# A change to a kernel

A Trainium2 kernel in raw Bass. Each change is traced through the code before it is run; then its result is given, and at the end why.

## The inputs

From the reference program:

~~~python
kernel_name = 'mk_cond_seq_d2_seqx_r2_972a48'
~~~

The reference program's inputs, by name, type and shape:

~~~text
x: float32 [8, 512, 512]
cond_256: float32 [8, 128]
L0_cond_attn_gamma_w: float32 [512, 128]
L0_cond_attn_beta_w: float32 [512, 128]
L0_cond_W_q: float32 [512, 512]
L0_cond_W_k: float32 [512, 512]
L0_cond_W_v: float32 [512, 512]
L0_cond_W_o: float32 [512, 512]
L0_cond_attn_alpha_w: float32 [512, 128]
L0_cond_ffn_gamma_w: float32 [512, 128]
L0_cond_ffn_beta_w: float32 [512, 128]
L0_cond_gate_w: float32 [2048, 512]
L0_cond_hidden_w: float32 [2048, 512]
L0_cond_out_w: float32 [512, 2048]
L0_cond_out_b: float32 [512]
L0_cond_ffn_alpha_w: float32 [512, 128]
L1_cond_norm_w: float32 [512, 128]
L1_cond_up_w: float32 [4096, 512]
L1_cond_down_w: float32 [512, 2048]
~~~

## The kernel

This version passes the check below. Parts that the changes do not touch are left out, as marked.

~~~python
import concourse.bass as bass
from concourse import mybir
from contextlib import ExitStack
B, L, D, HD, NH, DH, CD = 8, 512, 512, 2048, 16, 32, 128
KT = D // 128
JT = HD // 128
GR = NH // 4
UN = 16
# ... lines 9 to 17 stand in the diff
STACK = 12 * 16
JOBS_FIRST = (["Q0", "Q1", "V0", "V2"],
              ["K0", "K1", "V1", "V3"])
JOBS_TILE = (["Q0", "Q1", "Q2", "Q3", "V0", "V2", "O0", "O2"],
             ["K0", "R0", "K1", "R1", "K2", "R2", "K3", "R3", "V1", "V3", "O1", "O3"])
JOBS_LAST = (["Q0", "Q1", "O0", "O2"],
# ... lines 24 to 35 stand in the diff
    ctx = ExitStack()
    with ctx:
        base = (nc.sbuf_base + 63) // 64 * 64
        def place(name, shape, dt, at):
            return nc.alloc_sbuf_tensor_at(name, shape, dt, offset=base + at)
        def sem(name):
            return ctx.enter_context(nc.semaphore(name))
        KB = 1024
        W, H, X, SM = 0, 96 * KB, 144 * KB, 209664
        ident = place("ident", [128, 128], F, SM)
        ones = place("ones", [128, 128], F, SM + 512)
        mods = place("mods", [128, B, 8 * KT], F, SM + 1024)
        bo = place("bo", [128, KT], F, SM + 2048)
        wsum = place("wsum", [128, B], F, SM + 2112)
        negmax = place("negmax", [128, NU], F, SM + 2176)
        sums = place("sums", [128, 2, UN], F, SM + 2432)
        rec = place("rec", [128, UN], F, SM + 2560)
        amax = place("amax", [128, 2, KT], F, SM + 2624)
        ascale = place("ascale", [128, 2, KT], F, SM + 2656)
# ... lines 55 to 61 stand in the diff
        sq = place("sq", [128, 2, L], F, X + 40 * KB)
        ss = place("ss", [128, L], F, X + 44 * KB)
        rdiag = place("rdiag", [128, KT, 128], F, X + 46 * KB)
        wq = place("wq", [128, 2, 3, KT, D], R, W)
        QK = place("QK", [96, 2, 2, 4, L], R, W + 48 * KB)
        wo = place("wo", [128, 2, KT, D], R, W + 80 * KB)
        PT = place("PT", [128, 2, 4, 4, 128], F, H + 16 * KB)
        raw_qk = place("raw_qk", [128, 2, KT * D], F, H + 16 * KB)
        stage = place("stage", [128, 4, L], R, X)
        V = place("V", [128, 4, D], F, X + 8 * KB)
        P = place("P", [128, 4, L], F, X + 16 * KB)
        modraw = place("modraw", [128, MODS, D], F, X + 8 * KB)
        O = place("O", [128, 2, GR, L], R, X + 24 * KB)
        raw_vo = place("raw_vo", [128, 2, KT * D], F, X + 24 * KB)
# ... lines 76 to 79 left out
        up = place("up", [128, 2, 2, 2 * D], R, X)
        act = place("act", [128, 2, L], F, X + 32 * KB)
        ytmp = place("ytmp", [128, L], F, X + 56 * KB)
        rawB = place("rawB", [128, JT, 3 * D], F, W)
        dn = place("dn", [128, 2, 2, D], R, X + 16 * KB)
        hidden = place("hidden", [128, 2, 2, L], R, X + 24 * KB)
        prod = place("prod", [128, 2, L], F, X + 36 * KB)
        rawD2 = place("rawD2", [128, 2, D], F, X + 48 * KB)
        rawC = place("rawC", [128, JT, 2 * D], F, W)
# ... lines 89 to 91 left out
        wdq = place("wdq", [128, JT, D], BF, X + 16 * KB)
        q = place("q", [128, 4, L], BF, X + 36 * KB)
        diag = place("diag", [128, 2, KT, 128], F, X + 40 * KB)
        rawD = place("rawD", [128, 2, D], F, X + 56 * KB)
        fac = place("fac", [128, L], F, X + 58 * KB)
        bank = [ctx.enter_context(nc.psum_tensor(f"bank{i}", [128, 512], F)) for i in range(8)]
        S_BANK, T_BANK, PV_BANK, PJ_BANK = (0, 1, 2), (3, 4), 5, (6, 7)
        G_BANK, U_BANK, Y_BANK, C_BANK, N_BANK = 0, 1, (2, 3, 4, 5), 6, 7
        s_const = sem("s_const")
        s_modld = sem("s_modld")
        s_raw = [sem(f"s_raw{i}") for i in range(4)]
        s_xn = sem("s_xn")
        s_xr = sem("s_xr")
        s_store = sem("s_store")
        s_stk = [sem(f"s_stk{i}") for i in range(2)]
        s_wB = [sem(f"s_wB{i}") for i in range(2)]
        s_wC = [sem(f"s_wC{i}") for i in range(2)]
        s_d2 = sem("s_d2")
        s_dd = [sem(f"s_dd{i}") for i in range(2)]
# ... lines 111 to 118 stand in the diff
        s_xh = sem("s_xh")
        s_hi = sem("s_hi")
        s_lo = sem("s_lo")
        s_mod = sem("s_mod")
        s_modv = sem("s_modv")
        s_wh = sem("s_wh")
        s_wl = sem("s_wl")
        s_S = sem("s_S")
        s_nm = sem("s_nm")
        s_exp = sem("s_exp")
# ... lines 129 to 163 left out
        s_bf = sem("s_bf")
# ... lines 165 to 168 left out
        SCALE = (NH / D) ** 0.5
        EYE = ident[:, :].rearrange("p (o q) -> p o q", o=1).to_broadcast([128, KT, 128])
        def spread(v):
            return v.rearrange("p (c o) -> p c o", o=1).to_broadcast([128, KT, 128])
        def mod(b, which, kt):
            return mods[:, b, which * KT + kt:which * KT + kt + 1]
        def square(eng, T, kt, pool=False):
            if kt == 0:
                at_least(eng, s_xn, 16 * (T + 1))
            if kt >= 2:
                eng.wait_ge(s_ss, 3 * T + kt - 1)
            if pool:
                eng.tensor_tensor(sq[:, kt % 2], xn[:, kt], xn[:, kt], ALU.mult).then_inc(s_sq, 1)
            else:
                eng.activation(sq[:, kt % 2], xn[:, kt], ACT.Square).then_inc(s_sq, 1)
        def add_squares(dve, T, i):
            dve.wait_ge(s_sq, 4 * T + i + 2)
            if i == 0:
                dve.tensor_tensor(ss[:, :], sq[:, 0], sq[:, 1], ALU.add).then_inc(s_ss, 1)
            else:
                dve.wait_ge(s_ss, 3 * T + i)
                dve.tensor_tensor(ss[:, :], ss[:, :], sq[:, i - 1], ALU.add).then_inc(s_ss, 1)
        def norm_sum(pe, T, at):
            pe.wait_ge(s_ss, 3 * T + 3)
            for c in range(KT):
# ... lines 194 to 224 stand in the diff
            act_.wait_ge(s_nb, T + 1)
            act_.activation(ss[:, :], bank[at][:, :], ACT.Copy).then_inc(s_nr, 1)
        def norm_mul(dve, T, kt):
            dve.wait_ge(s_nr, T + 1)
            dve.tensor_tensor(xn[:, kt], xn[:, kt], ss[:, :], ALU.mult).then_inc(s_xm, 1)
        def norm_mod(act_, T, b, gamma, beta, kt):
            act_.wait_ge(s_xm, 4 * T + kt + 1)
            act_.activation(xn[:, kt], xn[:, kt], ACT.Identity, scale=mod(b, gamma, kt),
                            bias=mod(b, beta, kt)).then_inc(s_xh, 1)
        def norm_hi(act_, T, par, kt):
            act_.wait_ge(s_xh, 4 * T + kt + 1)
            act_.activation(h[:, par, 0, kt], xn[:, kt], ACT.Copy).then_inc(s_hi, 1)
        def norm_lo(dve, T, par, kt):
            dve.wait_ge(s_hi, 4 * T + kt + 1)
            dve.tensor_tensor(h[:, par, 1, kt], xn[:, kt], h[:, par, 0, kt],
                              ALU.subtract).then_inc(s_lo, 1)
        def h_ready(pe, T):
            pe.wait_ge(s_hi, 4 * T + 4)
            pe.wait_ge(s_lo, 4 * T + 4)
        def job(jobs, b, name):
            i = 0 if name in jobs[0] else 1
            k = jobs[i].index(name)
# ... lines 247 to 249 left out
        def bank_free(pe, jobs, b, name):
            i, before = job(jobs, b, name)
            at_least(pe, s_pjf[i], before)
            return bank[PJ_BANK[i]], s_pj[i]
        def job_done(eng, jobs, b, name):
            i, before = job(jobs, b, name)
            eng.wait_ge(s_pj[i], before + 1)
            return bank[PJ_BANK[i]], s_pjf[i]
        THREE = ((0, 0), (0, 1), (1, 0))
        def project_qk(pe, jobs, b, g, which, first, last):
            name = "QK"[which] + str(g % 4)
            i, _ = job(jobs, b, name)
            if first == 0:
# ... lines 263 to 270 stand in the diff
            i, _ = job(jobs, b, f"V{tt}")
            to = bank[PJ_BANK[i]]
            if first == 0:
                bank_free(pe, jobs, b, f"V{tt}")
            for k in range(first, last):
                kt, (a, c) = k // 3, THREE[k % 3]
                mm = pe.matmul(to[:, :], h[:, 0, a, kt, 128 * tt:128 * tt + 128], wq[:, c, 2, kt],
                               start=(k == 0), stop=(k == 11))
            if last == 12:
                mm.then_inc(s_pj[i], 1)
# ... lines 281 to 285 left out
        def stage_lo(dve, jobs, b, g, which, count):
            src, free = job_done(dve, jobs, b, "QK"[which] + str(g))
            dve.wait_ge(s_qh, count)
            dve.scalar_tensor_tensor(out=stage[:, 2 * which + 1], in0=src[:, :],
                                     scalar=SCALE if which == 0 else 1.0, in1=stage[:, 2 * which],
                                     op0=ALU.mult, op1=ALU.subtract).then_inc(free, 1)
# ... lines 292 to 297 left out
        def scores(pe, b, n):
# ... lines 299 to 303 left out
            pe.matmul(bank[S_BANK[n % 3]][:, :], QK[:, g % 2, 0, hh, 128 * qt:128 * qt + 128],
                      QK[:, g % 2, 1, hh], start=True, stop=True).then_inc(s_S, 1)
        def neg_max(dve, b, n):
            dve.wait_ge(s_S, NU * b + n + 1)
            dve.reduce_max(negmax[:, n:n + 1], bank[S_BANK[n % 3]][:, :], AX.X,
                           negate=True).then_inc(s_nm, 1)
        def probs(act_, b, n):
# ... lines 311 to 315 left out
            act_.activation(P[:, n % 4], bank[S_BANK[n % 3]][:, :], ACT.Exp, bias=negmax[:, n:n + 1],
                            accum_out=sums[:, n // UN % 2, n % UN:n % UN + 1]).then_inc(s_exp, 1)
        def transpose(pe, b, n):
            pe.wait_ge(s_exp, NU * b + n + 1)
            at_least(pe, (s_evA, s_evV)[n % 2], NU // 2 * b + n // 2)
            for kt in range(4):
                mm = pe.transpose(bank[T_BANK[n % 2]][:, 128 * kt:128 * kt + 128],
                                  P[:, n % 4, 128 * kt:128 * kt + 128], ident[:, :])
            mm.then_inc(s_T, 1)
        def evacuate(eng, b, n):
# ... lines 326 to 329 left out
            src = bank[T_BANK[n % 2]][:, :].rearrange("p (k q) -> p k q", k=4)
# ... lines 331 to 334 left out
        def values(pe, b, k, first=0, last=4):
# ... lines 336 to 344 left out
            for kt in range(first, last):
                for hh in range(4):
                    c = (4 * g + hh) * DH
                    mm = pe.matmul(bank[PV_BANK][32 * hh:32 * hh + 32, 128 * qt:128 * qt + 128],
                                   V[:, kt, c:c + DH], PT[:, k % 2, hh, kt],
                                   start=(kt == 0), stop=(kt == 3))
            if last == 4:
                mm.then_inc(s_PV, 1)
        def sums_to_features(pe, jobs, b, g):
            to, done = bank_free(pe, jobs, b, f"R{g}")
            pe.wait_ge(s_rb, GR * b + g + 1)
            for qt in range(4):
                mm = pe.transpose(to[:, 128 * qt:128 * qt + 128],
                                  Rb[:, qt].rearrange("p h d -> p (h d)"), ident[:, :])
            mm.then_inc(done, 1)
        def group_recip(dve, b, g):
            dve.wait_ge(s_exp, NU * b + UN * (g + 1))
            dve.reciprocal(rec[:, :], sums[:, g % 2]).then_inc(s_rec, 1)
# ... lines 363 to 366 left out
        def group_rx(act_, jobs, b, g):
            src, free = job_done(act_, jobs, b, f"R{g}")
            at_least(act_, s_of, GR * b + g)
            act_.activation(Rx[:, :], src[:, :], ACT.Copy).then_inc(free, 1)
        def group_norm(dve, jobs, b, g):
            i, before = job(jobs, b, f"R{g}")
            dve.wait_ge(s_pjf[i], before + 1)
            dve.wait_ge(s_PV, NU // 4 * b + 4 * (g + 1))
            dve.tensor_tensor(Of[:, :], bank[PV_BANK][:, :], Rx[:, :], ALU.mult).then_inc(s_of, 1)
# ... lines 376 to 382 left out
        def attn_out(pe, jobs, b, m):
# ... lines 384 to 387 left out
            for k in range(12):
                g, (a, c) = k // 3, THREE[k % 3]
                mm = pe.matmul(to[:, :], wo[:, a, g, 128 * m:128 * m + 128], O[:, c, g],
                               start=(k == 0), stop=(k == 11))
            mm.then_inc(done, 1)
        def v_read(act_, jobs, b, tt):
            src, free = job_done(act_, jobs, b, f"V{tt}")
            act_.activation(V[:, tt], src[:, :], ACT.Copy).then_inc(free, 1)
        def pe_A(pe, b, last):
            jobs = JOBS_LAST if last else JOBS_TILE
            for n in range(NU):
                g, u = n // UN, n % UN
                if n >= 3:
# ... lines 401 to 407 stand in the diff
                if n == N_SLOT:
                    pe.wait_ge(s_evV, NU // 2 * b + (n - LAG) // 2)
                    norm_sum(pe, b + 1, T_BANK[1])
                if n == ROWS_SLOT:
                    pe.wait_ge(s_evV, NU // 2 * b + (n - LAG) // 2)
                    norm_rows(pe, b + 1, T_BANK[1])
                first, end = VALUE_PARTS[n % 4]
                if n >= VLAG and first < end:
# ... lines 416 to 425 stand in the diff
                    if max(k, 12) < stop:
                        project_qk(pe, jobs, b, g, 1, max(k, 12) - 12, stop - 12)
            for n in range(NU - LAG, NU):
                transpose(pe, b, n)
                if n < NU - 1:
                    first, end = VALUE_PARTS[(n + LAG) % 4]
                    values(pe, b, NU // 4 - 2, first, end)
                if not last:
                    i = n - (NU - LAG)
# ... lines 435 to 444 left out
        def act_A(act_, b, last):
            jobs = JOBS_LAST if last else JOBS_TILE
            nb, gamma, beta = (0, F_G, F_B) if last else (b + 1, A_G, A_B)
            def stage_k(g, which):
                act_.wait_ge(s_stk[(g + 1) % 2], STACK * (2 * b + (g + 1) // 2 + 1))
                stage_hi(act_, jobs, b, g, which)
            for n in range(NU):
                g, u = n // UN, n % UN
                if n >= 3:
# ... lines 454 to 461 stand in the diff
                    stage_k(g - 1, 1)
                if u == 4 and g > 0:
                    group_rx(act_, jobs, b, g - 1)
                if u == 8 and g > 0:
# ... lines 466 to 477 stand in the diff
            group_rx(act_, jobs, b, 3)
            if not last:
                act_.wait_ge(s_PV, NU // 4 * (b + 1))
                v_read(act_, jobs, b, 0)
            group_hi(act_, b, 3)
            if not last:
                for tt in range(1, 4):
                    v_read(act_, jobs, b, tt)
                for n in range(3):
                    probs(act_, b + 1, n)
        def dve_A(dve, b, last):
            jobs = JOBS_LAST if last else JOBS_TILE
            for n in range(NU):
# ... lines 491 to 493 left out
                if n >= LAG and (n - LAG) % 2 == 1:
                    evacuate(dve, b, n - LAG)
                if u == 0 and g > 0:
                    group_recip(dve, b, g - 1)
                if u == 1 and g > 0:
                    group_repeat(dve, b, g - 1)
                    if g - 1 < 2 or not last:
                        stage_lo(dve, jobs, b, g - 1, 1, 2 * (GR * b + g + 1) + 2)
                if u == 6 and g > 0:
                    group_norm(dve, jobs, b, g - 1)
                if u == 9 and g > 0:
# ... lines 505 to 514 stand in the diff
            group_recip(dve, b, 3)
            group_repeat(dve, b, 3)
            evacuate(dve, b, NU - 1)
            group_norm(dve, jobs, b, 3)
            group_lo(dve, b, 3)
            dve.wait_ge(s_xr, 16 * (b + 1))
            for m in range(KT):
                src, free = job_done(dve, jobs, b, f"O{m}")
                dve.scalar_tensor_tensor(out=xr[:, m], in0=src[:, :], scalar=mod(b, A_A, m),
# ... lines 524 to 536 stand in the diff
            sp.dma_start(flat(xr), x[b]).then_inc(s_xr, 16)
            for g in range(2 if last else GR):
                if g == 2:
                    sp.wait_ge(s_lo, 4 * (b + 2))
                    sp.dma_start(flat(xn), following).then_inc(s_xn, 16)
                i, before = job(jobs, b, f"K{g}")
                sp.wait_ge(s_pjf[i], before + 1)
                stack(sp, g)
            if last:
                sp.wait_ge(s_lo, 4 * (b + 2))
# ... lines 547 to 562 left out
        def split_up_hi(act_, s, j, p, raw, loaded):
            act_.wait_ge(loaded[p], 16 * (j // 2 + 1) if isinstance(j, int) else 8 * j + 16 - 8 * p)
            at_least(act_, s_U, s - 1)
            act_.activation(up[:, p, 0], raw[:, j, 0:2 * D], ACT.Copy).then_inc(s_uh, 1)
        def split_up_lo(dve, s, j, p, raw):
            dve.wait_ge(s_uh, s + 1)
            dve.tensor_tensor(up[:, p, 1], raw[:, j, 0:2 * D], up[:, p, 0],
                              ALU.subtract).then_inc(s_ul, 1)
        def up_product(pe, s, p, par, half, to, done):
            for k in range(12):
                kt, (a, c) = k // 3, THREE[k % 3]
                mm = pe.matmul(bank[to][:, :], up[:, p, a, D * half + 128 * kt:D * half + 128 * kt + 128],
                               h[:, par, c, kt], start=(k == 0), stop=(k == 11))
            mm.then_inc(done, 1)
# ... lines 577 to 584 left out
        def activate(act_, s, p, j0, func):
            act_.wait_ge(s_G, s + 1)
            at_least(act_, s_mul, s if j0 else s - 1)
            act_.activation(act[:, p], bank[G_BANK][:, :], func).then_inc(s_act, 1)
        def out_product(pe, s, p, first, last):
            for ready in (s_dh, s_dl, s_hh, s_hl):
                pe.wait_ge(ready, s + 1)
            for m in range(KT):
                for k, (a, c) in enumerate(THREE):
                    mm = pe.matmul(bank[Y_BANK[m]][:, :], dn[:, p, a, 128 * m:128 * m + 128],
                                   hidden[:, p, c], start=(first and k == 0), stop=(last and k == 2))
            mm.then_inc(s_O, 1)
        def pe_B_step(pe, s, p, par, j0=False, after0=False):
# ... lines 598 to 601 left out
        def act_B_step(act_, s, j, p, j0=False, nxt=None):
# ... lines 603 to 607 left out
            act_.activation(dn[:, p, 0], rawB[:, j, 2 * D:3 * D], ACT.Copy).then_inc(s_dh, 1)
            act_.wait_ge(s_mul, s + 1)
            act_.activation(hidden[:, p, 0], prod[:, p], ACT.Copy).then_inc(s_hh, 1)
        def dve_B_step(dve, s, j, p, nxt=None):
            raw, _, jn = nxt or (rawB, s_wB, j + 1)
            if raw is not None:
                split_up_lo(dve, s + 1, jn, 1 - p, raw)
            dve.wait_ge(s_act, s + 1)
            dve.wait_ge(s_U, s + 1)
            dve.tensor_tensor(prod[:, p], bank[U_BANK][:, :], act[:, p], ALU.mult).then_inc(s_mul, 1)
            dve.wait_ge(s_dh, s + 1)
            dve.tensor_tensor(dn[:, p, 1], rawB[:, j, 2 * D:3 * D], dn[:, p, 0],
                              ALU.subtract).then_inc(s_dl, 1)
            dve.wait_ge(s_hh, s + 1)
# ... lines 622 to 657 stand in the diff
            pe_B_step(pe, s, 0, par, j0=True)
            at_least(pe, s_y, KT * t)
            pe_B_step(pe, s + 1, 1, par, after0=True)
            with pe.Fori(1, 5) as jj:
                for p in range(2):
                    pe_B_step(pe, s + 2 * jj + p, p, par)
            for j in range(10, JT):
                pe_B_step(pe, s + j, j % 2, par)
                norm_pe(pe, T + 1, j)
            out_product(pe, s + JT - 1, 1, False, True)
        def act_B(act_, t, par, nxt, b_next, gamma, beta):
# ... lines 669 to 675 left out
            with act_.Fori(1, 5) as jj:
                for p in range(2):
                    act_B_step(act_, s + 2 * jj + p, 2 * jj + p, p)
            for j in range(10, JT):
                act_B_step(act_, s + j, j, j % 2, nxt=nxt if j == JT - 1 else None)
                norm_act(act_, T + 1, 1 - par, j, b_next, gamma, beta)
        def dve_B(dve, t, par, nxt):
            T, s = B + t, JT * t
            dve_B_step(dve, s, 0, 0)
            dve_B_step(dve, s + 1, 1, 1)
            with dve.Fori(1, 5) as jj:
                for p in range(2):
# ... lines 688 to 694 stand in the diff
                at_least(dve, s_xo, KT * t + m)
                dve.tensor_scalar(ytmp[:, :], bank[Y_BANK[m]][:, :], bo[:, m:m + 1], mod(t, F_A, m),
                                  ALU.add, ALU.mult).then_inc(s_y, 1)
                dve.wait_ge(s_y, KT * t + m + 1)
                dve.tensor_tensor(xr[:, m], xr[:, m], ytmp[:, :], ALU.add).then_inc(s_xo, 1)
        def sp_B(sp, t, following, first=False, last=False):
            T = B + t
            sp.wait_ge(s_store, 16 * T)
            if first:
                for j in range(8, JT):
# ... lines 705 to 713 left out
            sp.wait_ge(s_lo, 4 * (T + 2))
# ... lines 715 to 719 left out
        def down(pe, t, j, slot, first=False, last=False):
# ... lines 721 to 723 left out
            for m in range(KT):
                mm = pe.matmul(bank[Y_BANK[m]][:, :], wdq[:, j, 128 * m:128 * m + 128], q[:, slot],
                               start=first, stop=last)
            mm.then_inc(s_D, 1)
        def pe_C(pe, t, par, prev=True, cur=True, norm=True):
            T, s = 2 * B + t, JT * (B + t)
            if cur:
                h_ready(pe, T)
                gate_up(pe, s, 0, par)
                if not prev:
                    pe.wait_ge(s_ab, B)
                    pe.matmul(bank[C_BANK][:, 0:B], ones[:, :], wsum[:, :], start=True,
                              stop=True).then_inc(s_wm, 1)
            if prev:
                pe.wait_ge(s_am, JT * t)
                for c in range(4):
                    mm = pe.transpose(bank[N_BANK][:, 128 * c:128 * c + 128],
                                      mx[:, 1 - par, 128 * c:128 * c + 128], ident[:, :])
                mm.then_inc(s_mt, 1)
# ... lines 743 to 745 left out
            if prev:
                pe.wait_ge(s_sc, 6 * (t - 1) + 5)
                pe.matmul(bank[C_BANK][:, :], ones[:, :], diag[:, 0].rearrange("p c q -> p (c q)"),
                          start=True, stop=True).then_inc(s_bs, 1)
                pe.wait_ge(s_sc, 6 * (t - 1) + 6)
                pe.matmul(bank[N_BANK][:, :], ones[:, :], diag[:, 1].rearrange("p c q -> p (c q)"),
                          start=True, stop=True).then_inc(s_bf, 1)
            if cur:
                value_up(pe, s + 1, 1, par)
            if prev:
                down(pe, t - 1, 0, 0, first=True)
            def step(j, r):
                if cur:
                    gate_up(pe, s + j, r % 2, par)
                    value_up(pe, s + j, r % 2, par)
                if prev:
                    down(pe, t - 1, j - 1, (r - 1) % 4)
            with pe.Fori(0, 2) as i:
                for r in range(4):
                    step(4 * i + (2 + r), 2 + r)
# ... lines 766 to 772 stand in the diff
                down(pe, t - 1, JT - 1, 3, last=True)
        def act_C(act_, t, par, prev=True, cur=True, norm=True):
            T, s = 2 * B + t, JT * (B + t)
            def step(j, p, j0=False, end=False, jp=None):
                if not cur:
                    return
                if not end:
                    split_up_hi(act_, s + j + 1, j + 1, 1 - p, rawC, s_wC)
                elif norm:
                    split_up_hi(act_, s + j + 1, 0, 1 - p, rawC, s_wC)
# ... lines 783 to 788 left out
            if prev:
                act_.wait_ge(s_bf, t)
                act_.wait_ge(s_y, KT * (B + t - 1))
                act_.activation(fac[:, :], bank[N_BANK][:, :], ACT.Copy).then_inc(s_fc, 1)
            if cur:
                with act_.Fori(0, 2) as i:
                    for r in range(4):
                        step(4 * i + (2 + r), r % 2, jp=hid[:, 4 * i + r])
            for j in range(10, JT):
                step(j, j % 2, end=(j == JT - 1))
                if norm:
                    norm_act(act_, T + 1, 1 - par, j, t + 1, C_G, ZERO)
        def dve_C(dve, t, par, prev=True, cur=True, norm=True):
            T, s = 2 * B + t, JT * (B + t)
            def product(j, p, jp):
# ... lines 804 to 806 left out
                dve.tensor_tensor(to, bank[U_BANK][:, :], act[:, p], ALU.mult).then_inc(s_mul, 1)
# ... lines 808 to 814 left out
            def quantise(j, slot, src, reuse):
                dve.tensor_tensor(src, src, bank[C_BANK][:, :], ALU.mult).then_inc(s_qm, 1)
# ... lines 817 to 819 left out
                dve.tensor_scalar(q[:, slot], src, ROUND, -ROUND, ALU.add, ALU.add).then_inc(s_q, 1)
            def scales():
                n = 6 * (t - 1)
                dve.wait_ge(s_mt, t)
                dve.reduce_max(amax[:, 0], bank[N_BANK][:, :].rearrange("p (c f) -> p c f", c=KT),
# ... lines 825 to 828 left out
                dve.reciprocal(ascale[:, 0], amax[:, 1]).then_inc(s_sc, 1)
                dve.tensor_scalar(afac[:, :], amax[:, 1], wmean[:, 3:4], None, ALU.mult).then_inc(s_sc, 1)
                dve.wait_ge(s_sc, n + 4)
                dve.scalar_tensor_tensor(out=diag[:, 0], in0=EYE, scalar=127.0, in1=spread(ascale[:, 0]),
                                         op0=ALU.mult, op1=ALU.mult).then_inc(s_sc, 1)
                dve.tensor_tensor(diag[:, 1], EYE, spread(afac[:, :]), ALU.mult).then_inc(s_sc, 1)
            def weights_mean():
                dve.wait_ge(s_wm, 1)
                dve.reduce_sum(wmean[:, 0:1], bank[C_BANK][:, 0:B], AX.X).then_inc(s_wc, 1)
                dve.wait_ge(s_wc, 1)
                dve.tensor_scalar(wmean[:, 1:2], wmean[:, 0:1], 1.0 / (D * HD), 1e-5, ALU.mult,
                                  ALU.max).then_inc(s_wc, 1)
                dve.wait_ge(s_wc, 2)
                dve.reciprocal(wmean[:, 2:3], wmean[:, 1:2]).then_inc(s_wc, 1)
                dve.tensor_scalar(wmean[:, 3:4], wmean[:, 1:2], 1.0 / 127, None, ALU.mult).then_inc(s_wc, 1)
                dve.wait_ge(s_wc, 4)
            def weights_quantise(j, p):
                dve.wait_ge(s_dd[p], 16 * (j // 2 + 1) if isinstance(j, int) else 8 * j + 16 - 8 * p)
                w = rawD[:, p]
                dve.tensor_scalar(w, w, wmean[:, 2:3], -1.0, ALU.mult, ALU.max).then_inc(s_wq, 1)
                dve.wait_ge(s_wq, 3 * j + 1)
                dve.tensor_scalar(w, w, 1.0, ROUND, ALU.min, ALU.add).then_inc(s_wq, 1)
                dve.wait_ge(s_wq, 3 * j + 2)
                dve.tensor_scalar(wdq[:, j], w, -ROUND, None, ALU.add).then_inc(s_wq, 1)
            if cur:
                split_up_lo(dve, s + 1, 1, 1, rawC)
            if prev:
# ... lines 856 to 863 left out
            if prev:
# ... lines 865 to 870 left out
            if prev:
# ... lines 872 to 875 left out
            def step(j, r, jp=None, ahead=True, end=False):
                if cur:
                    if not end:
                        split_up_lo(dve, s + j + 1, j + 1, 1 - r % 2, rawC)
                    elif norm:
                        split_up_lo(dve, s + j + 1, 0, 1 - r % 2, rawC)
                    product(j, r % 2, jp)
                if prev and ahead:
                    quantise(j + 2, (r + 2) % 4, hid[:, j], True)
                if not prev:
                    weights_quantise(j, r % 2)
                if cur:
                    maximum(j, r % 2)
            with dve.Fori(0, 2) as i:
                for r in range(4):
# ... lines 891 to 898 stand in the diff
                dve.wait_ge(s_fc, t)
                for m in range(KT):
                    n = KT * (B + t - 1) + m + 1
                    dve.wait_ge(s_xo, n - 1)
                    dve.tensor_tensor(ytmp[:, :], bank[Y_BANK[m]][:, :], fac[:, :],
                                      ALU.mult).then_inc(s_y, 1)
                    dve.wait_ge(s_y, n)
                    dve.tensor_tensor(xr[:, m], xr[:, m], ytmp[:, :], ALU.add).then_inc(s_xo, 1)
        def sp_C(sp, t, prev=True, following=None):
            T = 2 * B + t
            if not prev:
# ... lines 910 to 917 left out
                sp.dma_start(flat(xr), x2[t - 1]).then_inc(s_xr, 16)
            if following is not None:
                sp.wait_ge(s_lo, 4 * (T + 2))
                sp.dma_start(flat(xn), following).then_inc(s_xn, 16)
            if prev:
                sp.wait_ge(s_xo, KT * (B + t))
                sp.dma_start(out[t - 1], flat(xr)).then_inc(s_store, 16)
        block_ = ctx.enter_context(nc.Block())
        @block_.gpsimd
        def _(pool):
            pool.memset(ident[:, :], 0.0).then_inc(s_const, 1)
            pool.memset(ones[:, :], 1.0).then_inc(s_const, 1)
            pool.memset(eps[:, :], EPS).then_inc(s_const, 1)
            pool.memset(mods[:, :, ZERO * KT:], 0.0).then_inc(s_const, 1)
# ... lines 932 to 939 stand in the diff
            sp.dma_start(raw_qk[:, 0], wA[0]).then_inc(s_raw[0], 16)
            sp.dma_start(condT[:, :], cond).then_inc(s_modld, 16)
            sp.dma_start(modraw[:, :, :], modw).then_inc(s_modld, 16)
            sp.dma_start(bo[:, :], outb).then_inc(s_modld, 16)
            sp.dma_start(raw_qk[:, 1], wA[1]).then_inc(s_raw[1], 16)
            sp.dma_start(raw_vo[:, 0], wA[2]).then_inc(s_raw[2], 16)
            sp.dma_start(raw_vo[:, 1], wA[3]).then_inc(s_raw[3], 16)
            sp.wait_ge(s_lo, 4)
            sp.dma_start(flat(xn), x[1]).then_inc(s_xn, 16)
# ... lines 949 to 952 left out
            with sp.Fori(0, B - 2) as b:
# ... lines 954 to 957 left out
            with sp.Fori(1, B - 2) as t:
                sp_B(sp, t, x1[t + 2])
            sp_B(sp, B - 2, x2[0])
            sp_B(sp, B - 1, x2[1], last=True)
            sp_C(sp, 0, prev=False, following=x2[2])
            with sp.Fori(1, B - 2) as t:
                sp_C(sp, t, following=x2[t + 2])
            for t in range(B - 2, B + 1):
                sp_C(sp, t)
            sp.wait_ge(s_store, 16 * 3 * B)
        @block_.tensor
        def _(pe):
            pe.wait_ge(s_const, 5)
            pe.wait_ge(s_modld, 48)
            for m in range(MODS * KT):
                mm = pe.matmul(bank[PJ_BANK[1]][:, B * m:B * m + B],
                               modraw[:, m // KT, 128 * (m % KT):128 * (m % KT) + 128], condT[:, :],
                               start=True, stop=True)
            mm.then_inc(s_mod, 1)
            norm_sum(pe, 0, T_BANK[1])
            norm_rows(pe, 0, T_BANK[1])
            h_ready(pe, 0)
            pe.wait_ge(s_modv, 2)
            for g in range(2):
                for which in range(2):
                    pe.wait_ge(s_wh, which + 1)
# ... lines 984 to 986 left out
                    for k in range(12):
                        kt, (a, c) = k // 3, THREE[k % 3]
                        mm = pe.matmul(to[:, :], wq[:, a, which, kt, 128 * g:128 * g + 128],
                                       h[:, 0, c, kt], start=(k == 0), stop=(k == 11))
                    mm.then_inc(done, 1)
# ... lines 992 to 997 left out
            with pe.Fori(0, B - 1) as b:
                pe_A(pe, b, False)
            pe_A(pe, B - 1, True)
            with pe.Fori(0, B // 2) as i:
                for par in range(2):
                    pe_B(pe, 2 * i + par, par)
            pe_C(pe, 0, 0, prev=False)
            with pe.Fori(0, B // 2 - 1) as i:
                for par in (1, 0):
                    pe_C(pe, 2 * i + (2 - par), par)
            pe_C(pe, B - 1, 1, norm=False)
            pe_C(pe, B, 0, cur=False, norm=False)
        @block_.scalar
        def _(act_):
            act_.wait_ge(s_const, 3)
            square(act_, 0, 0)
            square(act_, 0, 1)
            square(act_, 0, 2)
            square(act_, 0, 3)
            def weights_hi(w):
                act_.wait_ge(s_raw[w], 16)
# ... lines 1019 to 1025 stand in the diff
            for kt in range(KT):
                norm_mod(act_, 0, 0, A_G, A_B, kt)
                norm_hi(act_, 0, 0, kt)
            for w in range(1, 4):
                weights_hi(w)
            for g in range(2):
                for which in range(2):
                    if g == 1:
                        act_.wait_ge(s_stk[0], STACK)
                    stage_hi(act_, JOBS_FIRST, 0, g, which)
# ... lines 1036 to 1039 left out
            with act_.Fori(0, B - 1) as b:
# ... lines 1041 to 1043 left out
            with act_.Fori(0, B // 2 - 1) as i:
# ... lines 1045 to 1048 left out
            act_C(act_, 0, 0, prev=False)
            with act_.Fori(0, B // 2 - 1) as i:
                for par in (1, 0):
                    act_C(act_, 2 * i + (2 - par), par)
            act_C(act_, B - 1, 1, norm=False)
            act_C(act_, B, 0, cur=False, norm=False)
        @block_.vector
        def _(dve):
            for i in range(3):
                add_squares(dve, 0, i)
            dve.wait_ge(s_mod, 1)
            src = bank[PJ_BANK[1]][:, 0:MODS * KT * B].rearrange("p (m b) -> p m b", b=B)
            to = mods[:, :, 0:MODS * KT].rearrange("p b m -> p m b")
            dve.tensor_copy(to[:, 0:C_G * KT], src[:, 0:C_G * KT]).then_inc(s_modv, 1)
            dve.tensor_scalar(to[:, C_G * KT:], src[:, C_G * KT:], 1.0, None, ALU.add).then_inc(s_modv, 1)
            dve.wait_ge(s_modv, 2)
            def weights_lo(w):
                dve.wait_ge(s_wh, w + 1)
                to = wq[:, 1, w] if w < 3 else wo[:, 1]
# ... lines 1068 to 1075 stand in the diff
            for kt in range(KT):
                norm_lo(dve, 0, 0, kt)
            for w in range(1, 4):
                weights_lo(w)
            for g in range(2):
                for which in range(2):
                    stage_lo(dve, JOBS_FIRST, 0, g, which, 2 * g + which + 1)
            for n in range(3):
                neg_max(dve, 0, n)
            with dve.Fori(0, B - 1) as b:
# ... lines 1086 to 1088 left out
            with dve.Fori(0, B // 2 - 1) as i:
# ... lines 1090 to 1093 left out
            dve_C(dve, 0, 0, prev=False)
            with dve.Fori(0, B // 2 - 1) as i:
                for par in (1, 0):
                    dve_C(dve, 2 * i + (2 - par), par)
            dve_C(dve, B - 1, 1, norm=False)
            dve_C(dve, B, 0, cur=False, norm=False)
_INS = ["x", "wA", "wB", "wC", "wD", "modw", "cond", "outb"]
def kernel(**inputs):
# ... lines 1102 to 1106 left out
    def hidden_blocks(w):
        return w.T.reshape(KT, 128, JT, 128).transpose(2, 1, 0, 3).reshape(JT, 128, D)
    g = {k.replace("L0_cond_", "").replace("L1_cond_", "L1_"): np.asarray(v) for k, v in inputs.items()}
    arrays = {
        "x": g["x"].transpose(0, 2, 1).reshape(B, KT, 128, L).transpose(0, 2, 1, 3).reshape(B, 128, KT * L),
        "wA": np.stack([feature_rows(g[k], KT).reshape(128, KT * D) for k in ("W_q", "W_k", "W_v", "W_o")]),
        "wB": np.concatenate([hidden_blocks(g["gate_w"]), hidden_blocks(g["hidden_w"]),
                              g["out_w"].T.reshape(JT, 128, D)], axis=2),
        "wC": np.concatenate([hidden_blocks(g["L1_up_w"][HD:]), hidden_blocks(g["L1_up_w"][:HD])], axis=2),
        "wD": g["L1_down_w"].T.reshape(JT, 128, D),
# ... lines 1117 to 1125 left out
    out = nc.dram_tensor("out", (B, 128, KT * L), mybir.dt.float32, kind="ExternalOutput").ap()
    build(nc, *args, out)
    got = run_bass_kernel_spmd(nc, [arrays], core_ids=[0]).results[0]["out"]
    return got.reshape(B, 128, KT, L).transpose(0, 3, 2, 1).reshape(B, L, D)
~~~

## The check

Each version is built for the chip and then run in the instruction-level simulator with its race detector on. The run must end, and the outputs must be finite and agree with the reference within bounds. A version can fail by a data race, a semaphore race, a deadlock, NaN or inf, wrong values, a read of memory that it has not written, or a refusal by the build. The simulator fills memory that was never written with NaN and refuses most reads of bytes that still belong to an earlier tile. The race detector takes semaphore waits and drains, with what follows from them, as order. Queue order serves between TensorE's matmuls and transposes, except in the row-tile case below; on another engine it does not order a compute instruction's write after an earlier compute instruction's read, whatever the distance. It also counts as data races, when nothing orders them, two engines on one PSUM bank and 32-partition quadrant, reads included; two matmuls from different row tiles of one tiling mode into one bank and quadrant; and two Pool instructions in which different Q7 cores both read or both write the same 16 partitions, the cores being counted from each operand's start partition. A wait on an engine's compute instruction covers its earlier compute instructions. Most reads of SBUF or PSUM bytes last written under another tensor's name are refused, padding included.

## Change 1, to the kernel above

~~~diff
--- before.py
+++ after.py
@@ -9,9 +9,12 @@
 NU = GR * UN
 LAG = 3
 VLAG = LAG + 4
-N_SLOT = LAG + 10
-ROWS_SLOT = LAG + 16
+N_SLOT = LAG + 2
+ROWS_SLOT = LAG + 8
+MOD_SLOTS = (15, 17, 19, 21)
+HI_SLOTS = (27, 29, 31, 32)
 EPS = 1e-6
+RSQRT = float(0x5F3759DF)
 MODS = 7
 A_G, A_B, A_A, F_G, F_B, F_A, C_G, ZERO = range(8)
 ROUND = 1.5 * 2.0 ** 23
@@ -24,12 +27,11 @@
              ["K0", "R0", "K1", "R1", "R2", "R3", "O1", "O3"])
 VALUE_PARTS = ((1, 3), (3, 4), (4, 4), (0, 1))
 PROJECT = (0, 2, 3, 1)
-PROJECT_LATE = (1, 2, 3, 2)
 def at_least(eng, semaphore, value):
     if not (isinstance(value, int) and value <= 0):
         eng.wait_ge(semaphore, value)
 def build(nc, x, wA, wB, wC, wD, modw, cond, outb, out):
-    F, R, BF = mybir.dt.float32, mybir.dt.float32r, mybir.dt.bfloat16
+    F, R, BF, I = mybir.dt.float32, mybir.dt.float32r, mybir.dt.bfloat16, mybir.dt.int32
     ALU, ACT, AX = mybir.AluOpType, mybir.ActivationFunctionType, mybir.AxisListType
     x1 = nc.dram_tensor("x1", (B, 128, KT * L), F, kind="Internal").ap()
     x2 = nc.dram_tensor("x2", (B, 128, KT * L), F, kind="Internal").ap()
@@ -55,7 +57,7 @@
         afac = place("afac", [128, KT], F, SM + 2688)
         wmean = place("wmean", [128, 4], F, SM + 2720)
         eps = place("eps", [128, 1], F, SM + 2752)
-        nrm = place("nrm", [128, 5, KT], F, SM + 2784)
+        nrm = place("nrm", [128, 3, KT], F, SM + 2784)
         h = place("h", [128, 2, 2, KT, L], R, H)
         xn = place("xn", [128, KT, L], F, 128 * KB)
         xr = place("xr", [128, KT, L], F, 136 * KB)
@@ -111,8 +113,10 @@
         s_sq = sem("s_sq")
         s_ss = sem("s_ss")
         s_nps = sem("s_nps")
-        s_rt = sem("s_rt")
         s_rc = sem("s_rc")
+        s_nt = sem("s_nt")
+        s_rd = sem("s_rd")
+        s_hu = sem("s_hu")
         s_nb = sem("s_nb")
         s_nr = sem("s_nr")
         s_xm = sem("s_xm")
@@ -194,31 +198,33 @@
                 mm = pe.matmul(bank[at][:, c:c + 1], ss[:, 128 * c:128 * c + 128], ones[:, 0:1],
                                start=True, stop=True)
             mm.then_inc(s_nps, 1)
-        def norm_recip(dve, T, at, part):
-            n = 6 * T
-            ms, rt, r0, rr, r1 = (nrm[:, i] for i in range(5))
-            if part == 0:
-                dve.wait_ge(s_nps, T + 1)
-                dve.tensor_scalar(ms, bank[at][:, 0:KT], 1.0 / D, EPS, ALU.mult, ALU.add).then_inc(s_rc, 1)
-            elif part == 1:
-                dve.wait_ge(s_rt, T + 1)
-                dve.reciprocal(r0, rt).then_inc(s_rc, 1)
-                dve.wait_ge(s_rc, n + 2)
-                dve.tensor_tensor(rr, r0, r0, ALU.mult).then_inc(s_rc, 1)
-                dve.wait_ge(s_rc, n + 3)
-                dve.scalar_tensor_tensor(out=rr, in0=rr, scalar=-0.5, in1=ms, op0=ALU.mult,
-                                         op1=ALU.mult).then_inc(s_rc, 1)
-            else:
-                dve.wait_ge(s_rc, n + 4)
-                dve.scalar_tensor_tensor(out=r1, in0=rr, scalar=1.5, in1=r0, op0=ALU.add,
-                                         op1=ALU.mult).then_inc(s_rc, 1)
-                dve.wait_ge(s_rc, n + 5)
-                dve.tensor_tensor(rdiag[:, :, :], EYE, spread(r1), ALU.mult).then_inc(s_rc, 1)
-        def root(act_, T):
-            act_.wait_ge(s_rc, 6 * T + 1)
-            act_.activation(nrm[:, 1], nrm[:, 0], ACT.Sqrt).then_inc(s_rt, 1)
+        def norm_start(dve, T, at):
+            dve.wait_ge(s_nps, T + 1)
+            dve.tensor_scalar(nrm[:, 0], bank[at][:, 0:KT], 1.0 / D, EPS, ALU.mult, ALU.add).then_inc(s_rc, 1)
+            dve.wait_ge(s_rc, 3 * T + 1)
+            dve.tensor_scalar(nrm[:, 1].bitcast(I), nrm[:, 0].bitcast(I), 1, None,
+                              ALU.logical_shift_right).then_inc(s_rc, 1)
+            dve.wait_ge(s_rc, 3 * T + 2)
+            dve.tensor_scalar(nrm[:, 2].bitcast(I), nrm[:, 1].bitcast(I), -1.0, RSQRT, ALU.mult,
+                              ALU.add).then_inc(s_rc, 1)
+        def norm_newton(pool, T):
+            ms, c, r = nrm[:, 0], nrm[:, 1], nrm[:, 2]
+            pool.wait_ge(s_rc, 3 * T + 3)
+            for i in range(3):
+                n = 12 * T + 4 * i
+                if i:
+                    pool.wait_ge(s_nt, n)
+                pool.tensor_tensor(c, r, r, ALU.mult).then_inc(s_nt, 1)
+                pool.wait_ge(s_nt, n + 1)
+                pool.tensor_tensor(c, c, ms, ALU.mult).then_inc(s_nt, 1)
+                pool.wait_ge(s_nt, n + 2)
+                pool.tensor_scalar(c, c, -0.5, 1.5, ALU.mult, ALU.add).then_inc(s_nt, 1)
+                pool.wait_ge(s_nt, n + 3)
+                pool.tensor_tensor(r, r, c, ALU.mult).then_inc(s_nt, 1)
+            pool.wait_ge(s_nt, 12 * T + 12)
+            pool.tensor_tensor(rdiag[:, :, :], EYE, spread(r), ALU.mult).then_inc(s_rd, 1)
         def norm_rows(pe, T, at):
-            pe.wait_ge(s_rc, 6 * T + 6)
+            pe.wait_ge(s_rd, T + 1)
             pe.matmul(bank[at][:, :], ones[:, :], rdiag[:, :, :].rearrange("p c q -> p (c q)"),
                       start=True, stop=True).then_inc(s_nb, 1)
         def norm_copy(act_, T, at):
@@ -263,8 +269,12 @@
                 bank_free(pe, jobs, b, name)
             for k in range(first, last):
                 kt, (a, c) = k // 3, THREE[k % 3]
+                if name == "Q2" and k % 3 == 0:
+                    pe.wait_ge(s_lo, 4 * (b + 1) + kt + 1)
                 mm = pe.matmul(bank[PJ_BANK[i]][:, :], wq[:, a, which, kt, 128 * FEATS[g]:128 * FEATS[g] + 128],
                                h[:, 0, c, kt], start=(k == 0), stop=(k == 11))
+                if name == "K1" and k % 3 == 2 and k < 11:
+                    mm.then_inc(s_hu, 1)
             if last == 12:
                 mm.then_inc(s_pj[i], 1)
         def project_v(pe, jobs, b, tt, first=0, last=12):
@@ -401,7 +411,7 @@
                     scores(pe, b, n)
                 if n >= LAG:
                     if n == N_SLOT + 1:
-                        pe.wait_ge(s_rc, 6 * (b + 1) + 1)
+                        pe.wait_ge(s_rc, 3 * (b + 1) + 1)
                     if n == ROWS_SLOT + 1:
                         pe.wait_ge(s_nr, b + 2)
                     transpose(pe, b, n - LAG)
@@ -416,10 +426,8 @@
                     values(pe, b, (n - VLAG) // 4, first, end)
                 if u == 3 and g > 0:
                     sums_to_features(pe, jobs, b, g - 1)
-                if g == 2 and u == 4 and not last:
-                    h_ready(pe, b + 1)
                 if g < 2 or not last:
-                    plan = (0,) * 4 + PROJECT_LATE * 3 if g == 2 else PROJECT * 4
+                    plan = PROJECT * 4
                     k, stop = sum(plan[:u]), sum(plan[:u + 1])
                     if k < min(stop, 12):
                         project_qk(pe, jobs, b, g, 0, k, min(stop, 12))
@@ -454,8 +462,6 @@
                     probs(act_, b, n)
                 if n >= LAG and (n - LAG) % 2 == 0:
                     evacuate(act_, b, n - LAG)
-                if n == N_SLOT + 1:
-                    root(act_, b + 1)
                 if n == ROWS_SLOT:
                     norm_copy(act_, b + 1, T_BANK[1])
                 if u == 0 and g > 0 and (g - 1 < 2 or not last):
@@ -466,12 +472,15 @@
                     group_hi(act_, b, g - 1)
                 if u == 11 and (g < 2 or not last):
                     stage_k(g, 0)
-                if g == 1 and 12 <= u:
-                    norm_mod(act_, b + 1, nb, gamma, beta, u - 12)
-                if g == 2 and u < 4:
-                    if u == 0:
+                if n in MOD_SLOTS:
+                    norm_mod(act_, b + 1, nb, gamma, beta, MOD_SLOTS.index(n))
+                if n in HI_SLOTS:
+                    kt = HI_SLOTS.index(n)
+                    if kt < 3:
+                        act_.wait_ge(s_hu, 3 * b + kt + 1)
+                    else:
                         job_done(act_, jobs, b, "K1")
-                    norm_hi(act_, b + 1, 0, u)
+                    norm_hi(act_, b + 1, 0, kt)
             if not last:
                 stage_k(3, 1)
             evacuate(act_, b, NU - 2)
@@ -505,10 +514,8 @@
                     group_lo(dve, b, g - 1)
                 if u == 12 and (g < 2 or not last):
                     stage_lo(dve, jobs, b, g, 0, 2 * (GR * b + g + 2) + 1)
-                if n in (N_SLOT, N_SLOT + 3, N_SLOT + 4):
-                    norm_recip(dve, b + 1, T_BANK[1], (N_SLOT, N_SLOT + 3, N_SLOT + 4).index(n))
-                if g == 2 and 1 <= u < 5:
-                    norm_lo(dve, b + 1, 0, u - 1)
+                if n == N_SLOT:
+                    norm_start(dve, b + 1, T_BANK[1])
             evacuate(dve, b, NU - 3)
             if not last:
                 stage_lo(dve, jobs, b, 3, 1, 2 * (GR * b + 5) + 2)
@@ -524,13 +531,16 @@
                                          in1=xr[:, m], op0=ALU.mult, op1=ALU.add).then_inc(free, 1)
                 if m > 0 and not last:
                     neg_max(dve, b + 1, m - 1)
-        def pool_A(pool, b):
+        def pool_norm(pool, T, par):
             for kt in range(KT):
-                square(pool, b + 1, kt, pool=True)
+                square(pool, T, kt, pool=True)
                 if kt > 0:
-                    add_squares(pool, b + 1, kt - 1)
+                    add_squares(pool, T, kt - 1)
+            norm_newton(pool, T)
             for kt in range(KT):
-                norm_mul(pool, b + 1, kt)
+                norm_mul(pool, T, kt)
+            for kt in range(KT):
+                norm_lo(pool, T, par, kt)
         def sp_A(sp, b, last, following):
             jobs = JOBS_LAST if last else JOBS_TILE
             at_least(sp, s_store, 16 * b)
@@ -622,36 +632,17 @@
             dve.tensor_tensor(hidden[:, p, 1], prod[:, p], hidden[:, p, 0],
                               ALU.subtract).then_inc(s_hl, 1)
         def norm_pe(pe, T, j):
+            if j == 10:
+                norm_sum(pe, T, N_BANK)
             if j == 11:
-                norm_sum(pe, T, N_BANK)
-            if j == 12:
                 norm_rows(pe, T, N_BANK)
         def norm_act(act_, T, par, j, b, gamma, beta):
-            if j in (10, 11):
-                square(act_, T, 2 * j - 20)
-                square(act_, T, 2 * j - 19)
-            if j == 11:
-                root(act_, T)
             if j == 12:
                 norm_copy(act_, T, N_BANK)
-            if j >= 13:
-                for kt in range((0, 1, 3)[j - 13], (1, 3, 4)[j - 13]):
+            if j in (13, 14):
+                for kt in (2 * j - 26, 2 * j - 25):
                     norm_mod(act_, T, b, gamma, beta, kt)
                     norm_hi(act_, T, par, kt)
-        def norm_dve(dve, T, par, j):
-            if j == 10:
-                add_squares(dve, T, 0)
-            if j == 11:
-                add_squares(dve, T, 1)
-                add_squares(dve, T, 2)
-                for part in range(3):
-                    norm_recip(dve, T, N_BANK, part)
-            if j in (12, 13):
-                norm_mul(dve, T, 2 * j - 24)
-                norm_mul(dve, T, 2 * j - 23)
-            if j >= 14:
-                for kt in (2 * j - 28, 2 * j - 27):
-                    norm_lo(dve, T, par, kt)
         def pe_B(pe, t, par):
             T, s = B + t, JT * t
             h_ready(pe, T)
@@ -688,7 +679,8 @@
                     dve_B_step(dve, s + 2 * jj + p, 2 * jj + p, p)
             for j in range(10, JT):
                 dve_B_step(dve, s + j, j, j % 2, nxt=nxt if j == JT - 1 else None)
-                norm_dve(dve, T + 1, 1 - par, j)
+                if j == 10:
+                    norm_start(dve, T + 1, N_BANK)
             dve.wait_ge(s_O, s + JT)
             dve.wait_ge(s_xr, 16 * (T + 1))
             for m in range(KT):
@@ -766,7 +758,7 @@
             for j in range(10, JT):
                 step(j, j)
                 if norm:
-                    if prev and j == 11:
+                    if prev and j == 10:
                         pe.wait_ge(s_fc, t)
                     norm_pe(pe, T + 1, j)
             if prev:
@@ -891,8 +883,8 @@
                     step(4 * i + (2 + r), 2 + r)
             for j in range(10, JT):
                 step(j, j, jp=j, ahead=(j < JT - 2), end=(j == JT - 1))
-                if norm:
-                    norm_dve(dve, T + 1, 1 - par, j)
+                if norm and j == 10:
+                    norm_start(dve, T + 1, N_BANK)
             if prev:
                 dve.wait_ge(s_D, JT * t)
                 dve.wait_ge(s_xr, 16 * T)
@@ -932,8 +924,13 @@
             pool.wait_ge(s_const, 4)
             pool.affine_select(out=ident[:, :], in_=ident[:, :], compare_op=ALU.not_equal, fill=1.0,
                                base=0, pattern=[[-1, 128]], channel_multiplier=1).then_inc(s_const, 1)
-            with pool.Fori(0, B) as b:
-                pool_A(pool, b)
+            norm_newton(pool, 0)
+            with pool.Fori(1, B + 1) as T:
+                pool_norm(pool, T, 0)
+            with pool.Fori(0, B - 1) as i:
+                for par in (1, 0):
+                    pool_norm(pool, 2 * i + (B + 2 - par), par)
+            pool_norm(pool, 3 * B - 1, 1)
         @block_.sync
         def _(sp):
             sp.dma_start(flat(xn), x[0]).then_inc(s_xn, 16)
@@ -1019,7 +1016,6 @@
                 to = wq[:, 0, w] if w < 3 else wo[:, 0]
                 src = (raw_qk, raw_vo)[w // 2][:, w % 2].rearrange("p (k d) -> p k d", k=KT)
                 act_.activation(to, src, ACT.Copy).then_inc(s_wh, 1)
-            root(act_, 0)
             weights_hi(0)
             act_.wait_ge(s_modv, 2)
             norm_copy(act_, 0, T_BANK[1])
@@ -1068,8 +1064,7 @@
                 hi = wq[:, 0, w] if w < 3 else wo[:, 0]
                 src = (raw_qk, raw_vo)[w // 2][:, w % 2].rearrange("p (k d) -> p k d", k=KT)
                 dve.tensor_tensor(to, src, hi, ALU.subtract).then_inc(s_wl, 1)
-            for part in range(3):
-                norm_recip(dve, 0, T_BANK[1], part)
+            norm_start(dve, 0, T_BANK[1])
             weights_lo(0)
             for kt in range(KT):
                 norm_mul(dve, 0, kt)
~~~

### Trace

1. Hunks in order.
- Constants: `N_SLOT` 13→5, `ROWS_SLOT` 19→11, new `MOD_SLOTS`, `HI_SLOTS`, `RSQRT`; `PROJECT_LATE` and its plan go.
- `nrm` shrinks from 5 to 3 rows. `s_rt` goes; `s_nt`, `s_rd`, `s_hu` come.
- `norm_recip` and `root` become `norm_start` (DVE) and `norm_newton` (Pool, writing `nrm` and `rdiag`).
- `project_qk`: Q2 waits `s_lo` per kt, K1 increments `s_hu`.
- `pe_A`, `act_A`, `dve_A`: slots move and `h_ready` goes.
- `pool_A` becomes `pool_norm`: squares, sums, Newton, `norm_mul`, `norm_lo`, for every T from 1 to 3B-1.
- Phases B and C: `norm_act` loses its squares, `norm_dve` goes, `norm_sum` and `norm_rows` move to j = 10 and 11.
- Prologue: DVE `norm_start`, Pool `norm_newton(pool, 0)`.

2. Is the arithmetic legal and close enough? The shift is on int32 views on DVE, raw bits. Then `-1.0` times the integer plus `float(0x5F3759DF)` runs in fp32, rounding the integer to about 24 bits; three Newton rounds absorb that. Pool touches only SBUF here (`nrm`, `ident`, `rdiag`, `sq`, `ss`, `xn`, `h`), so the PSUM ban does not bite; the one PSUM read, `bank[at][:, 0:KT]`, stays on DVE.

3. Counts. `s_rc` rises by 3 per T, all on DVE; `s_nt` by 12 per T; `s_rd` by 1. T=0: Pool waits `s_rc` 3, then `s_nt` 1, 2, 3, 4, ..., 12, then writes `rdiag`. Is `ident` visible to that read? `affine_select` precedes the Newton instructions on Pool, and the wait for `s_nt` 12 covers it. T=1: `s_rc` 6, `s_nt` 13 to 24. Does DVE rewrite `nrm[:, 0]` while Pool reads the old one? `norm_start` waits `s_nps`, from `norm_sum`, from `s_ss`, from Pool's later adds. Ordered.

4. T coverage: `Fori(1, 9)` gives 1..8 with par 0; the second loop, i=0..6, gives 9 (par 1), 10 (par 0), ..., 22 (par 0); the last is 23 with par 1. Phases B and C use par = t % 2 for T = 8+t and 16+t, which agrees.

5. Phase A bank 4. Slot 5: odd transposes issued so far are just n=1, and the wait is `s_evV` >= (5-3)//2 = 1. Slot 6 waits `s_rc` 3(b+1)+1 before transpose 3. Slot 11: odd ones 1, 3, 5, 7, and the wait is 4; slot 12 waits `s_nr` b+2. The bank is shared safely.

6. Phase A `h`. K1 runs at g=1; with `PROJECT * 4` the cumulative sums reach 12 at u=7, then 14, 17, 18, 18, 20, 23, 24 at u=9..15. So kt 0's three products end at n=26, kt 1's at 27, kt 2's at 30 and kt 3's at 31; ACT asks at 27, 29, 31 and 32. `s_hu` has 3 per tile: 3b+1..3b+3, and k=11 carries `s_pj`. Q2 begins at n=33 and waits `s_lo` 4(b+1)+1; Pool's lo for kt 0 follows ACT's slot 27. No cycle, and matmuls complete in order, so the increments cover the reads.

7. Pool's own reuse. `add_squares` at i=0 of the next T overwrites `ss` that `norm_mul` read; its wait on `s_sq` is met by Pool squares issued after those multiplies. `square` kt=0 waits `s_xn`, which SP loads after `s_lo`, so it is after the earlier reads of `sq`. Mixed owners of `s_lo`, `s_xm`, `s_sq`, `s_ss`: T=0 is finished before x[1] is loaded (`sp.wait_ge(s_lo, 4)`), hence ordered.

8. Moving the squares from ACT's j = 10, 11 to "as soon as xn is loaded" changes when `sq`, `ss` and `rdiag` are live. Which bytes are these? `sq` is X+40 KB, 2×512×4 = 4096 bytes, so X+40..44 KB; `ss` is 44..46; `rdiag` 46..48. Phase B names printed there: `up` 0..16, `dn` 16..24, `hidden` 24..32, `act` 32..36, `prod` 36..40, `rawD2` 48..52, `ytmp` 56..58. Disjoint. Phase C: `wdq` 16..32, `q` 36..40, and `diag = place("diag", [128, 2, KT, 128], F, X + 40 * KB)`, 2×4×128×4 = 4096 bytes: exactly the bytes of `sq`.

9. Does any wait keep the two apart in phase C? `sp_C(sp, 0, prev=False, following=x2[2])` waits `s_lo` 4×18 = 72, that is, T=17 normalised, then loads `xn` for T=18. Pool then runs `square(pool, 18, 0, pool=True)`, gated only by `at_least(eng, s_xn, 16 * (T + 1))`, and writes `sq`; later squares wait only Pool's own `s_ss`. T=17's lo lands near j = 14 of t=0, so this falls around the start of t=1.

10. On the other side, at t=1, `scales()` on DVE waits `s_mt` 1 and `s_sc` values and writes `diag[:, 0]` and `diag[:, 1]`; PE reads them for `s_bs` and `s_bf`. `s_mt` comes from PE after `s_am`, the phase-C maxima. None of the printed waits depends on Pool's T=18 squares; DVE meets those only through `s_nps` at j = 10 of t=1. Nor does Pool's square wait on `s_sc`, `s_bs` or `s_bf`. Previously ACT squared at j = 10, after `act_.wait_ge(s_bf, t)` for `fac`, so the removed lines carried the order. Lines 910-917 of `sp_C` are left out; for t=0 a wait there would keep the two apart only if it also covered the use of `diag` at t=1.

11. The same pairing recurs for each later t through t=6: T=t+18's load follows T=t+17's lo, with the next `diag` unsynchronised. Phase C's bank 7 is closed: `norm_sum` at j = 10 waits `s_fc` t.

12. Weighing: the phase A slots, counts and banks close. The overlap of `sq` (Pool) and `diag` (DVE writes, PE reads) is unordered on any schedule, and the detector needs no actual corruption. If timing interleaves badly, wrong scales or a refused read under another name could follow, but the unordered write-write pair arises first. The forecast is a data race on X+40..44 KB early in phase C.

Verdict before the run: it fails with a data race (chance of passing: 5 in 100).

### Result

The version read memory that it had not written, or went out of bounds.

~~~text
RuntimeError: Attempt to read data for sbuf tensor sq_66 (id: 23) accessed memory that's potentially conflicting with
  - diag_98 (line 42, 
~~~

## Trying a fix

Steps 8 to 10 found this fault. The cut message names the read of `sq_66` against `diag_98`: the bytes X+40..44 KB. Pool's squares for T=17+t must wait for `s_bf` t; the return order already runs through `s_ss`, `s_nps` and `norm_start`.

~~~diff
--- before.py
+++ after.py
@@ -928,7 +928,12 @@
             with pool.Fori(1, B + 1) as T:
                 pool_norm(pool, T, 0)
-            with pool.Fori(0, B - 1) as i:
+            with pool.Fori(0, B // 2) as i:
                 for par in (1, 0):
                     pool_norm(pool, 2 * i + (B + 2 - par), par)
+            with pool.Fori(0, B // 2 - 1) as i:
+                for par in (1, 0):
+                    pool.wait_ge(s_bf, 2 * i + (1 - par))
+                    pool_norm(pool, 2 * i + (2 * B + 2 - par), par)
+            pool.wait_ge(s_bf, B - 2)
             pool_norm(pool, 3 * B - 1, 1)
         @block_.sync
~~~

The loops still cover T=9 to 23 with the same parity, and the waits count 0 to 6. PE's `s_bf` t comes before its j = 10 wait for Pool's sums, so no cycle appears. `norm_start` at j = 10 orders the next `diag` write after Pool's reads of `sq`. The remaining risk is a second fault in a left-out line or in the earlier use of `ss` and `rdiag`; that is smaller than the case for passing. Chance of passing: 77 in 100.

The patched version passed the check.

The patched version passed in the simulator, and was not run on a chip. That bears out that Pool's early squares clashed with `diag`, and that the patch cures the clash. Every square now runs either before the `diag` write or after PE's reads. T=17 waits for a count of 0, which orders nothing and is not needed. Given up is Pool's head start on the squares of T=18 to T=23 before `s_bf`. The printed code shows no other place to mend.

## Why change 1 failed

The deciding rule comes from the check: most reads of SBUF or PSUM bytes last written under another tensor's name are refused. Pool's `add_squares` reads `sq` after separate instructions have written it, so a `diag` write in between makes that read refusable.

Before the change, phase C's squares sat on ACT at j = 10 and 11, behind `act_.wait_ge(s_bf, t)`.

Results on a chip could be wrong too (not run): nothing orders the accesses, and the Trainium skill's architecture page calls unsynchronised access to the same memory a real hazard. Sums of squares or quantisation scales could be corrupted.

The trace in hindsight. Steps 8 to 10 found the right pair, bytes and missing wait. Step 12 picked the wrong report: it said a refused read "under another name could follow, but the unordered write-write pair arises first". That assumed, without checking, that the race report comes before the read refusal. The check printed both rules, and the two names on the bytes were in step 8. The printed text does not say which report is raised first, so only the weighing was open.

Step 11 miscounts: it carries T=t+18 "through t=6", which would be T=24, but the last norm is T=23. The clash runs over T=18 to T=23 against the `diag` of t=1 to t=6. The arithmetic of steps 3 to 6 recounts correctly. The trace named no second fault, and the patched version showed none.

To carry over. When work moves to an engine that can run ahead, list the scratch it touches, find every buffer placed on the same bytes, and check which wait on the old engine kept them apart. With two names on those bytes, weigh a refused read beside a race.
